# A change to a kernel

A Trainium2 kernel in raw Bass. Each change is traced through the code before it is run; then its result is given, and at the end why.

## The inputs

From the reference program:

~~~python
kernel_name = 'mk_gnn_resnorm_d4_gnn_r8_680c00'
~~~

The reference program's inputs, by name, type and shape:

~~~text
x: float32 [12500, 32]
src: int32 [412500]
dst: int32 [412500]
edge_attr_16: float32 [412500, 16]
edge_attr_3: float32 [412500, 3]
edge_weight: float32 [412500]
L0_gnn_w1a: float32 [48, 96]
L0_gnn_b1a: float32 [96]
L0_gnn_w1b: float32 [96, 96]
L0_gnn_b1b: float32 [96]
L0_gnn_w2a: float32 [128, 48]
L0_gnn_b2a: float32 [48]
L0_gnn_w2b: float32 [48, 32]
L0_gnn_b2b: float32 [32]
L3_gnn_w1: float32 [1, 64]
L3_gnn_b1: float32 [64]
L3_gnn_w2: float32 [64, 384]
L3_gnn_b2: float32 [384]
~~~

## The kernel

This version passes the check below. Parts that the changes do not touch are left out, as marked.

~~~python
import math
import concourse.bass as bass
from concourse import mybir
from contextlib import ExitStack
F32 = mybir.dt.float32
BF16 = mybir.dt.bfloat16
FP8 = mybir.dt.float8e4
I32 = mybir.dt.int32
U8 = mybir.dt.uint8
ALU = mybir.AluOpType
ACT = mybir.ActivationFunctionType
AX = mybir.AxisListType
N, E, D = 12500, 412500, 32
P = 128
NB = (N + P - 1) // P
NPAD = NB * P
LAST = N - (NB - 1) * P
EP = 125
COLS = E // EP
G = 10
GE = G * EP
NG = E // GE
PAIRS = NG // 2
DE, DI, DH = 16, 48, 96
HID = 64
STEPS, ALPHA = 10, 0.1
EPS = 1e-5
CB = 7
CW = CB * P
HW = CW // 2
NCH = NB // CB
HH = 14
HG = NB // HH
PLANE = NCH * HG * P * HH * CW
SPARE = -(-PLANE // (1 << 19)) << 19
DIGITS = 5
BATCH = 30
KPAD = EP * (COLS + 20)
NODE_BITS = 14
DST_MASK = (1 << NODE_BITS) - 1
DIV_CB = (9363, 16)
DIV_HH = (4682, 16)
TESTS = [48, 64, 128, 512, 2048, 8192, 32768, 131072]
NT = len(TESTS)
def view(ap, offset, dims):
    return bass.AP(ap.tensor, ap.offset + offset, [list(ap.ap[0])] + [list(d) for d in dims])
def plane_part(plane, u):
# ... lines 48 to 55 stand in the diff
    ctx = ExitStack()
    with ctx:
        k = Build()
        k.io, k.out = io, out
        def sem(name):
            return ctx.enter_context(nc.semaphore(name))
        def sb(name, shape, dt, stack=ctx):
            return stack.enter_context(nc.sbuf_tensor(name, shape, dt))
        def pb(name, shape, dt, stack):
            return stack.enter_context(nc.psum_tensor(name, shape, dt))
        k.sem, k.sb, k.pb = sem, sb, pb
        def dram(name, shape, dt):
            return nc.dram_tensor(name, shape, dt, kind="Internal").ap()
        k.planes = [dram(f"multiplicity_digit{d}", (SPARE + E, 1), U8) for d in range(DIGITS)]
        k.keys_d = dram("edge_keys", (KPAD + E + KPAD,), I32)
        k.dst_d = dram("dst_float", (E,), F32)
        k.hist_d = dram("src_split", (E, 2), BF16)
        k.xin_d = dram("edge_inputs", (NG, EP, G * DI), F32)
        k.dir_d = dram("edge_directions", (E, 5), F32)
        k.range_d = dram("block_ranges", (2, NG), I32)
        k.x3_d = dram("x_after_layer3", (NPAD, D), F32)
        k.x = sb("x", [P, NB, D], F32)
        k.iota = sb("iota", [P, P], F32)
        k.ident = sb("ident", [P, P], F32)
        k.ctl = sb("ctl", [1, 8], I32)
        k.table = sb("block_table", [1, 2, NG], I32)
        k.small = sb("small", [P, NB, 2], F32)
        with ExitStack() as scatter_data:
            k.index = sb("scatter_index", [EP, COLS], I32, scatter_data)
            k.digit = sb("scatter_digit", [EP, DIGITS, COLS], U8, scatter_data)
            with ExitStack() as s:
                prepare(nc, k, s)
            with ExitStack() as s:
                edge_network(nc, k, s)
        with ExitStack() as s:
            propagate(nc, k, s)
        with ExitStack() as s:
            tensor_messages(nc, k, s)
def prepare(nc, k, s):
    sb, pb, sem, io = k.sb, k.pb, k.sem, k.io
    iota_i = sb("iota_i", [P, 2, P], I32, s)
    pcol = sb("pcol", [P, 1], F32, s)
    dst = sb("dst_i", [EP, COLS], I32, s)
    src = sb("src_i", [EP, COLS], I32, s)
    key = sb("key", [EP, COLS], I32, s)
    ta = sb("ta", [EP, COLS], I32, s)
    tb = sb("tb", [EP, COLS], I32, s)
    near = [sb(f"near_keys{n}", [EP, COLS], I32, s) for n in range(2)]
    zeros = sb("zeros_u8", [P, HH * CW], U8, s)
    minus = view(view(k.digit[:], 0, [[1, DIGITS * COLS]]).bitcast(I32), 0, [[1, KPAD // EP]])
    mult = view(ta[:], 0, [[1, COLS]]).bitcast(F32)
    behind = src[:].bitcast(F32)
    number = dst
    tests = sb("tests", [P, 16], F32, s)
    row = sb("row", [16, 32], F32, s)
    weights = sb("weights", [1, 16], F32, s)
# ... lines 112 to 132 left out
    idx_loaded = [sem(f"idx_loaded{m}") for m in range(2)]
    ea_loaded = [sem(f"ea_loaded{m}") for m in range(2)]
    gathered = [sem(f"gathered{m}") for m in range(2)]
    xin_stored = [sem(f"xin_stored{m}") for m in range(2)]
# ... lines 137 to 140 left out
    with nc.Block() as block:
        @block.sync
        def _(sp):
# ... lines 144 to 158 left out
            sp.dma_start(k.hist_d.rearrange("(p c) t -> p (c t)", p=EP), near[1][:].bitcast(BF16)).then_inc(packed_stored, 16)
            sp.wait_ge(rng_ready, 1)
            sp.dma_start(k.range_d.rearrange("t (p g) -> p t g", g=GR), rng_i[:]).then_inc(rng_stored, 16)
            sp.wait_ge(rng_stored, 16)
            for t in range(2):
                sp.dma_start(k.table[0:1, t, :], k.range_d[t:t + 1, :]).then_inc(rng_back, 16)
            sp.wait_ge(x_loaded, 32)
            sp.wait_ge(rng_back, 32)
            sp.wait_ge(key_stored, 16)
            sp.wait_ge(minus_stored, 32)
            sp.wait_ge(packed_stored, 32)
            for n, far in enumerate(TESTS + [1]):
                if n >= 2:
                    sp.wait_ge(near_used, n - 1)
                sp.dma_start(near[n % 2][:], resident(k.keys_d[KPAD + far:KPAD + far + E])).then_inc(near_loaded[n % 2], 16)
            sp.wait_ge(bound_ready, 1)
            bound = sp.value_load(k.ctl[0:1, 0:1], min_val=2, max_val=E)
            sp.wait_ge(near_used, NT + 1)
            with sp.Fori(1, bound + 1) as far:
                for n in range(2):
                    if n == 0:
                        at = far * -1 + KPAD
                    else:
                        at = far + KPAD
                    sp.wait_ge(near_used, far * 2 + (NT - 2 + n))
                    sp.dma_start(near[n][:], resident(k.keys_d[bass.ds(at, E)])).then_inc(near_loaded[n], 16)
        @block.gpsimd
        def _(pool):
            pool.iota(iota_i[:, 0, :], [[1, P]], base=0, channel_multiplier=0).then_inc(iota_done, 1)
            pool.iota(iota_i[:, 1, 0:1], [[0, 1]], base=0, channel_multiplier=1).then_inc(iota_done, 1)
            pool.wait_ge(dst_used, 1)
            pool.iota(number[:], [[1, COLS]], base=0, channel_multiplier=COLS).then_inc(iota_done, 1)
            def gather(i, m, first):
                n = i + 1
                await_alone(pool, idx_loaded[m], n * 16)
                if not first:
                    await_alone(pool, xin_stored[m], i * 16)
                for j in range(G):
                    pool.indirect_dma_start(xin[m][:, j, 0:D], None, io["x"],
                                            bass.IndirectOffsetOnAxis(idx[m][:, j:j + 1], 0)).then_inc(gathered[m], 16)
            for m in range(2):
                gather(0, m, True)
            with pool.Fori(1, PAIRS) as i:
                for m in range(2):
                    gather(i, m, False)
        @block.scalar
        def _(act):
            def load(i, m):
                act.dma_start(idx[m][:], k.idx_view[bass.ds(i * 2 + m, 1), :, :].rearrange("a p j -> (a p) j")).then_inc(idx_loaded[m], 16)
                act.dma_start(view(ea[m][:], 0, [[1, G * DE]]), ea_view[bass.ds(i * 2 + m, 1), :, :].rearrange("a p j -> (a p) j")).then_inc(ea_loaded[m], 16)
            def group(i, m, first, last):
                if not (last and m == 1):
                    load(i + m, 1 - m)
                if not first:
                    act.wait_ge(xin_stored[m], i * 16)
                act.wait_ge(ea_loaded[m], (i + 1) * 16)
                nc.scalar.copy(xin[m][:, :, D:DI], ea[m][:]).then_inc(ea_copied, 1)
                act.wait_ge(gathered[m], (i + 1) * (16 * G))
                act.wait_ge(ea_copied, i * 2 + (m + 1))
                act.dma_start(k.xin_d[bass.ds(i * 2 + m, 1), :, :].rearrange("a p j -> (a p) j"),
                              view(xin[m][:], 0, [[1, G * DI]])).then_inc(xin_stored[m], 16)
            load(0, 0)
            for m in range(2):
                group(0, m, True, False)
            act.wait_ge(zero_ready, 1)
            with act.Fori(1, NCH * HG + 1) as i:
                for m in range(2):
                    group(i, m, False, False)
                act.dma_start(plane_part(k.planes[0], i - 1), zeros[:]).then_inc(planes_zeroed, 16)
            with act.Fori(NCH * HG + 1, PAIRS - 1) as i:
                for m in range(2):
# ... lines 230 to 232 left out
            for m in range(2):
                act.wait_ge(xin_stored[m], PAIRS * 16)
            act.wait_ge(planes_zeroed, NCH * HG * 16)
        @block.vector
        def _(dve):
# ... lines 238 to 339 left out
            bound = dve.value_load(k.ctl[0:1, 0:1], min_val=2, max_val=E)
# ... lines 341 to 375 left out
            planes = dve.value_load(k.ctl[0:1, 1:2], min_val=1, max_val=DIGITS)
# ... lines 377 to 392 left out
class Visits:
# ... lines 394 to 416 left out
        self.before = dve.alloc_register(f"{self.name}_block_before")
# ... lines 418 to 425 left out
    def blocks(self, eng, g):
        table = self.k.table
        first = eng.value_load(table[0:1, 0, bass.ds(g, 1)], min_val=0, max_val=NB - 1)
        end = eng.value_load(table[0:1, 1, bass.ds(g, 1)], min_val=1, max_val=NB)
        return first, end
    def add(self, dve, v):
        at = dve.snap(self.before, min_val=0, max_val=NB)
        dve.wait_ge(self.product_done, v + 1)
        dve.wait_ge(self.added, v + 1)
        part = self.total[:, bass.ds(at * P, P)]
        self.nc.vector.tensor_tensor(part, part, view(self.ps[:], ((v + 1) % 2) * 512, [[1, P]]), ALU.add).then_inc(self.added, 1)
    def group_dve(self, dve, g, dst):
        first, end = self.blocks(dve, g)
        with dve.Fori(first, end) as b:
            v = dve.snap(self.count, min_val=0, max_val=NG * NB)
# ... lines 441 to 447 left out
    def finish_dve(self, dve):
        self.add(dve, dve.snap(self.count, min_val=0, max_val=NG * NB))
    def group_pe(self, pe, g, rows):
        first, end = self.blocks(pe, g)
        with pe.Fori(first, end):
            v = pe.snap(self.count_pe, min_val=0, max_val=NG * NB)
# ... lines 454 to 485 left out
def edge_network(nc, k, s):
    sb, pb, sem, io = k.sb, k.pb, k.sem, k.io
# ... lines 488 to 502 left out
    w2b = sb("w2b", [DI + 1, D], F32, s)
    stage_i = [sb(f"stage_i{m}", [EP, BATCH], I32, s) for m in range(2)]
    stage_v = [sb(f"stage_v{m}", [EP, BATCH], U8, s) for m in range(2)]
    weights_zero, weights_loaded = sem("e_weights_zero"), sem("e_weights_loaded")
    loaded = [sem(f"e_loaded{m}") for m in range(2)]
    group_read = sem("e_group_read")
    xt_ready, xt_evac, h_ready, h_evac = (sem("e_" + x) for x in ("xt_ready", "xt_evac", "h_ready", "h_evac"))
    hist_ready, hist_done = sem("hist_ready"), sem("hist_done")
    staged = [sem(f"staged{m}") for m in range(2)]
    stored = [sem(f"digits_stored{m}") for m in range(2)]
    cleared, clear_ready = sem("cleared"), sem("clear_ready")
    SUB = [(0, 4), (4, 4), (8, 2)]
    HT = 5
    zeros = sb("e_zeros", [P, CW], U8, s)
    RC = 132
    rel = sb("rel", [EP, RC, 3], F32, s)
    square = sb("rel_square", [EP, RC, 3], F32, s)
    norm = sb("rel_norm", [EP, RC], F32, s)
    unit = sb("rel_unit", [EP, RC, 5], F32, s)
    rel_loaded, unit_stored, unit_ready, norm_ready, root_ready = (sem(x) for x in (
        "rel_loaded", "unit_stored", "unit_ready", "norm_ready", "rel_root_ready"))
    with ExitStack() as q:
        vis = Visits(nc, k, s, q, "e", M1)
        xt_ps = pb("xt_ps", [DI, 3, 512], F32, q)
        h_ps = pb("h_ps", [EP, 2, 512], F32, q)
        hist_ps = pb("hist_ps", [P, NB], F32, q)
        with nc.Block() as block:
            @block.gpsimd
            def _(pool):
                planes = pool.value_load(k.ctl[0:1, 1:2], min_val=1, max_val=DIGITS)
                pool.wait_ge(clear_ready, 1)
                batches = COLS // BATCH
                def store_plane(d):
                    def batch(i, m, first):
                        if not first:
                            await_alone(pool, stored[m], pool.snap(issued[m], min_val=16 * BATCH, max_val=1 << 24))
                        at = (i * 2 + m) * BATCH
                        nc.gpsimd.tensor_copy(stage_i[m][:], k.index[:, bass.ds(at, BATCH)]).then_inc(staged[m], 1)
                        nc.gpsimd.tensor_copy(stage_v[m][:], k.digit[:, d, bass.ds(at, BATCH)]).then_inc(staged[m], 1)
                        pool.reg_add(turns[m], turns[m], 2)
                        await_alone(pool, staged[m], pool.snap(turns[m], min_val=2, max_val=1 << 24))
                        for j in range(BATCH):
                            pool.indirect_dma_start(k.planes[d], bass.IndirectOffsetOnAxis(stage_i[m][:, j:j + 1], 0),
                                                    stage_v[m][:, j:j + 1], None).then_inc(stored[m], 16)
                        pool.reg_add(issued[m], issued[m], 16 * BATCH)
                    for m in range(2):
                        batch(0, m, d == 0)
                    with pool.Fori(1, batches // 2) as i:
                        for m in range(2):
                            batch(i, m, False)
                issued = [pool.alloc_register(f"issued{m}") for m in range(2)]
                turns = [pool.alloc_register(f"turns{m}") for m in range(2)]
                for r in issued + turns:
                    pool.reg_mov(r, 0)
                store_plane(0)
                for d in range(1, DIGITS):
                    with pool.If(planes > d):
                        with pool.Fori(0, NCH * HG * HH) as u:
                            part = k.planes[d][0:PLANE, :].rearrange("(u p n) o -> u p (n o)", p=P, n=CW)[bass.ds(u, 1), :, :]
                            pool.dma_start(part.rearrange("a p n -> (a p) n"), zeros[:]).then_inc(cleared, 16)
                        pool.wait_ge(cleared, NCH * HG * HH * 16 * d)
                        store_plane(d)
                for m in range(2):
                    await_alone(pool, stored[m], pool.snap(issued[m], min_val=16 * BATCH, max_val=1 << 24))
            @block.sync
            def _(sp):
                sp.wait_ge(weights_zero, 1)
                w = [(w1a[0:DI, :], io["L0_gnn_w1a"]), (w1a[DI:DI + 1, :], io["L0_gnn_b1a"].rearrange("(o n) -> o n", o=1)),
                     (w1b[0:DH, 0:DH], io["L0_gnn_w1b"]), (w1b[DH:M1, 0:DH], io["L0_gnn_b1b"].rearrange("(o n) -> o n", o=1)),
                     (w2x[:], io["L0_gnn_w2a"][0:D, :]), (w2g[:], io["L0_gnn_w2a"][D:D + DH, :]),
                     (b2a[:], io["L0_gnn_b2a"].rearrange("(n o) -> n o", o=1)),
                     (w2b[0:DI, :], io["L0_gnn_w2b"]), (w2b[DI:DI + 1, :], io["L0_gnn_b2b"].rearrange("(o n) -> o n", o=1))]
                for to, frm in w:
                    sp.dma_start(to, frm).then_inc(weights_loaded, 16)
                def columns(a, c, width):
                    return a.rearrange("(p e) f -> p (e f)", p=EP)[:, bass.ds(c * (RC * width), RC * width)]
                sp.dma_start(view(rel[:], 0, [[1, RC * 3]]), columns(io["edge_attr_3"], 0, 3)).then_inc(rel_loaded, 16)
                with sp.Fori(1, COLS // RC) as c:
                    sp.wait_ge(unit_ready, c)
                    sp.dma_start(columns(k.dir_d, c - 1, 5), view(unit[:], 0, [[1, RC * 5]])).then_inc(unit_stored, 16)
                    sp.dma_start(view(rel[:], 0, [[1, RC * 3]]), columns(io["edge_attr_3"], c, 3)).then_inc(rel_loaded, 16)
                sp.wait_ge(unit_ready, COLS // RC)
                sp.dma_start(columns(k.dir_d, COLS // RC - 1, 5), view(unit[:], 0, [[1, RC * 5]])).then_inc(unit_stored, 16)
                def load(i, m, first):
                    g = i * 2 + m
                    if not first:
                        sp.wait_ge(group_read, g - 1)
                        sp.wait_ge(xt_ready, g * 3 - 3)
                    def part(a):
                        return a[bass.ds(g, 1), :, :].rearrange("a p c -> (a p) c")
                    sp.dma_start(view(xin[m][:], 0, [[1, G * DI]]), part(k.xin_d)).then_inc(loaded[m], 16)
                    sp.dma_start(dst[m][:], part(k.dst_d.rearrange("(g p c) -> g p c", p=EP, c=G))).then_inc(loaded[m], 16)
                    sp.dma_start(view(split[m][:], 0, [[1, 2 * G]]),
                                 part(k.hist_d.rearrange("(g p c) t -> g p (c t)", p=EP, c=G))).then_inc(loaded[m], 16)
                for m in range(2):
                    load(0, m, True)
                with sp.Fori(1, PAIRS) as i:
                    for m in range(2):
                        load(i, m, False)
                sp.wait_ge(unit_stored, COLS // RC * 16)
            @block.tensor
            def _(pe):
                def group(i, m, first):
                    n = i * 2 + m
                    pe.wait_ge(loaded[m], (i + 1) * 48)
                    for b, (t0, tn) in enumerate(SUB):
                        if not first:
                            await_alone(pe, xt_evac, n * 3 + (b - 2))
                        for t in range(t0, t0 + tn):
                            mm = nc.tensor.transpose(xt_ps[:, b, (t - t0) * EP:(t - t0 + 1) * EP], xin[m][:, t, :],
                                                     k.ident[0:EP, 0:EP])
                        mm.then_inc(xt_ready, 1)
                    for b in range(2):
                        pe.wait_ge(xt_evac, n * 3 + (2 + b))
                        if not first:
                            pe.wait_ge(h_evac, n * 2 + (b - 1))
                        for t in range(HT):
                            mm = nc.tensor.matmul(h_ps[:, b, t * DH:(t + 1) * DH],
                                                  xt[:, m, (b * HT + t) * EP:(b * HT + t + 1) * EP], w1a[:],
                                                  start=True, stop=True)
                        mm.then_inc(h_ready, 1)
                    if not first:
                        pe.wait_ge(h_evac, n * 2)
                        vis.group_pe(pe, n - 1, lambda j: hid[1 - m][:, j, :])
                    pe.wait_ge(hist_ready, n + 1)
                    for j in range(G):
                        mm = nc.tensor.matmul(hist_ps[:], hist_lo[:, j, :], hist_hi[:, j, :], start=False,
                                              stop=False, skip_group_check=True)
                    mm.then_inc(hist_done, 1)
                pe.wait_ge(weights_loaded, 16 * 9)
                vis.start_pe(pe)
                nc.tensor.matmul(hist_ps[:], vis.zero[0:1, :], vis.zero[0:1, 0:NB], start=True, stop=False,
                                 skip_group_check=True)
                group(0, 0, True)
                group(0, 1, False)
                with pe.Fori(1, PAIRS) as i:
                    for m in range(2):
                        group(i, m, False)
                pe.wait_ge(h_evac, 2 * NG)
                vis.group_pe(pe, NG - 1, lambda j: hid[1][:, j, :])
            @block.scalar
            def _(act):
                with act.Fori(0, COLS // RC) as c:
# ... lines 646 to 648 left out
                def group(i, m, first):
                    n = i * 2 + m
                    for b, (t0, tn) in enumerate(SUB):
                        act.wait_ge(xt_ready, n * 3 + (b + 1))
                        nc.scalar.copy(xt[0:DI, m, t0 * EP:(t0 + tn) * EP], xt_ps[:, b, 0:tn * EP]).then_inc(xt_evac, 1)
# ... lines 654 to 701 left out
                       ALU.is_equal).then_inc(hist_ready, 1)
                    vis.group_dve(dve, n, dst[m][:])
                    dve.drain().then_inc(group_read, 1)
                group(0, 0, True)
                group(0, 1, False)
                with dve.Fori(1, PAIRS) as i:
                    for m in range(2):
                        group(i, m, False)
                vis.finish_dve(dve)
                dve.wait_ge(hist_done, NG)
                nc.vector.tensor_copy(view(k.small[:], 1, [[2, NB]]), hist_ps[:])
    node_network(nc, k, vis, w1b, count_row, w2x, w2g, b2a, w2b, s)
HALVES = [(0, 4 * P), (4 * P, CW - 4 * P)]
def node_network(nc, k, vis, w1b, count_row, w2x, w2g, b2a, w2b, s):
    sb, pb, sem = k.sb, k.pb, k.sem
    M1 = DH + 1
    stage = sb("x_stage", [P, CB, D], F32, s)
    x_t = sb("x_t", [D, CW], F32, s)
    agg = sb("agg_t", [M1, CW], F32, s)
    inv = sb("inv_count", [DH, CW], F32, s)
    h2 = sb("h2", [DI + 1, CW], F32, s)
    names = ("staged", "turned", "turned_copied", "sums", "sums_copied", "counts", "mean", "h2", "h2_copied", "out", "taken")
    (staged, turned, turned_copied, sums_ready, sums_copied, counts_ready, mean_ready, h2_ready, h2_copied,
     out_ready, taken) = (sem("n_" + x) for x in names)
    ones_ready = sem("n_ones_ready")
    with ExitStack() as q:
        x_ps = pb("n_x_ps", [D, 2, 512], F32, q)
        a_ps = pb("n_a_ps", [M1, 2, 512], F32, q)
        c_ps = pb("n_c_ps", [DH, 2, 512], F32, q)
        o_ps = pb("n_o_ps", [P, 512], F32, q)
        with nc.Block() as block:
            @block.tensor
            def _(pe):
                def chunk(c, first):
                    await_alone(pe, staged, c + 1)
                    for j in range(CB):
                        mm = nc.tensor.transpose(x_ps[:, j // 4, (j % 4) * P:(j % 4 + 1) * P], stage[:, j, :], k.ident[:])
                    mm.then_inc(turned, 1)
                    for b, (at, n) in enumerate(HALVES):
                        mm = nc.tensor.matmul(a_ps[:, b, 0:n], w1b[:], vis.total[:, bass.ds(c * CW + at, n)], start=True, stop=True)
                    mm.then_inc(sums_ready, 1)
                    pe.wait_ge(sums_copied, c + 1)
                    for b, (at, n) in enumerate(HALVES):
                        mm = nc.tensor.matmul(c_ps[:, b, 0:n], count_row[:], agg[:, at:at + n], start=True, stop=True)
                    mm.then_inc(counts_ready, 1)
                    if not first:
                        pe.wait_ge(taken, c)
                    for j in range(CB):
                        mm = nc.tensor.matmul(o_ps[:, CB * D + j:CB * D + j + 1], agg[:, j * P:(j + 1) * P],
                                              k.ident[0:M1, DH:M1], start=True, stop=True)
                    mm.then_inc(counts_ready, 1)
                    pe.wait_ge(mean_ready, c + 1)
                    pe.wait_ge(turned_copied, c + 1)
                    for b, (at, n) in enumerate(HALVES):
                        nc.tensor.matmul(a_ps[0:DI, b, 0:n], w2g[:], agg[0:DH, at:at + n], start=True, stop=False)
                        mm = nc.tensor.matmul(a_ps[0:DI, b, 0:n], w2x[:], x_t[:, at:at + n], start=False, stop=True)
                    mm.then_inc(h2_ready, 1)
                    pe.wait_ge(h2_copied, c + 1)
                    for j in range(CB):
                        mm = nc.tensor.matmul(o_ps[:, j * D:(j + 1) * D], h2[:, j * P:(j + 1) * P], w2b[:], start=True, stop=True)
                    mm.then_inc(out_ready, 1)
                chunk(0, True)
                with pe.Fori(1, NCH) as c:
                    chunk(c, False)
            @block.scalar
            def _(act):
                act.wait_ge(ones_ready, 1)
                def chunk(c, first):
                    if not first:
                        act.wait_ge(taken, c)
                    nc.scalar.copy(stage[:], k.x[:, bass.ds(c * CB, CB), :]).then_inc(staged, 1)
# ... lines 773 to 803 left out
def propagate(nc, k, s):
    sb, pb, sem = k.sb, k.pb, k.sem
# ... lines 806 to 815 left out
    a_loaded = [sem(f"a_loaded{h}") for h in range(HG)]
    a_used = sem("a_used")
    parts_ready = sem("parts_ready")
# ... lines 819 to 822 left out
    with ExitStack() as q:
        prod = [pb(f"p_prod{m}", [3 * D, 2, 512], F32, q) for m in range(2)]
        back = [pb(f"p_back{m}", [P, CB * D], F32, q) for m in range(2)]
        with nc.Block() as block:
            def each_chunk(eng, u, planes, body):
                with eng.Fori(0, planes) as d:
                    with eng.Fori(0, NCH // 2) as c2:
                        n = eng.snap(u, min_val=0, max_val=passes * DIGITS * NCH)
                        body(n, d, c2)
                        eng.reg_add(u, u, 1)
            @block.sync
            def _(sp):
                planes = sp.value_load(k.ctl[0:1, 1:2], min_val=1, max_val=DIGITS)
                u = sp.alloc_register("pairs_sp")
                sp.reg_mov(u, 0)
                def load_plane(d):
                    with sp.Fori(0, NCH // 2) as c2:
                        n = sp.snap(u, min_val=0, max_val=passes * DIGITS * NCH)
                        for m in range(2):
                            for h in range(HG):
                                sp.wait_ge(a_used, n * (2 * HG) + (HG * m + h + 1))
                                sp.dma_start(view(slots[h][:], 0, [[1, HH * CW]]),
                                             plane_part(k.planes[d], c2 * (2 * HG) + (m * HG + h))).then_inc(a_loaded[h], 16)
                        sp.reg_add(u, u, 1)
                with sp.Fori(0, passes):
                    load_plane(0)
                    for d in range(1, DIGITS):
                        with sp.If(planes > d):
                            load_plane(d)
                sp.wait_ge(x_ready, 1)
                sp.dma_start(k.x3_d.rearrange("(b p) f -> p b f", p=P), k.x[:]).then_inc(x_stored, 16)
                sp.wait_ge(x_stored, 16)
            @block.tensor
            def _(pe):
                planes = pe.value_load(k.ctl[0:1, 1:2], min_val=1, max_val=DIGITS)
                u = pe.alloc_register("pairs_pe")
                pe.reg_mov(u, 0)
                pe.sem_inc(a_used, HG)
                pe.sem_inc(summed, 2)
                def body(n, d, c2):
                    for m in range(2):
                        pe.wait_ge(product_copied, n * 2 + (m + 1))
                        for h in range(HG):
                            await_alone(pe, a_loaded[h], n * 32 + 16 * (m + 1))
                            for j in range(HH):
                                for w in range(2):
                                    mm = nc.tensor.matmul(prod[m][:, w, 0:HW], parts[:, h * HH + j, :],
                                                          slots[h][:, j, w * HW:(w + 1) * HW].bitcast(FP8),
                                                          start=(h == 0 and j == 0), stop=(h == HG - 1 and j == HH - 1))
                            mm.then_inc(a_used, 1)
                        pe.drain().then_inc(product_ready, 1)
                    for m in range(2):
                        pe.wait_ge(product_copied, n * 2 + (m + 3))
                        pe.wait_ge(taken, n * 2 + (m + 1))
                        for j in range(CB):
                            mm = nc.tensor.matmul(back[m][:, j * D:(j + 1) * D], turned[:, m, j * P:(j + 1) * P],
                                                  select[:, bass.ds(d * D, D)], start=True, stop=True)
                        mm.then_inc(summed, 1)
                with pe.Fori(0, passes) as p:
                    await_alone(pe, parts_ready, p + 1)
                    each_chunk(pe, u, planes, body)
            @block.scalar
            def _(act):
                planes = act.value_load(k.ctl[0:1, 1:2], min_val=1, max_val=DIGITS)
                u = act.alloc_register("pairs_act")
                act.reg_mov(u, 0)
                act.sem_inc(product_copied, 2)
                layer_norm(nc, None, act, k, k.x, None, mean, var, (norm_in, norm_out), 1)
                act.wait_ge(norm_in, 2)
                nc.scalar.sqrt(norms[:], norms[:]).then_inc(norm_out, 1)
                def body(n, d, c2):
                    for m in range(2):
                        act.wait_ge(product_ready, n * 2 + (m + 1))
                        act.wait_ge(summed, n * 2 + (m + 1))
                        nc.scalar.copy(view(turned[:], m * CW, [[HW, 2], [1, HW]]),
                                       view(prod[m][:], 0, [[512, 2], [1, HW]])).then_inc(product_copied, 1)
                with act.Fori(0, STEPS):
                    each_chunk(act, u, planes, body)
                layer_norm(nc, None, act, k, k.x, None, mean, var, (norm_in, norm_out), 3)
                each_chunk(act, u, planes, body)
                layer_norm(nc, None, act, k, k.x, None, mean, var, (norm_in, norm_out), 4)
            @block.vector
            def _(dve):
                tt, ts = nc.vector.tensor_tensor, nc.vector.tensor_scalar
                planes = dve.value_load(k.ctl[0:1, 1:2], min_val=1, max_val=DIGITS)
                u = dve.alloc_register("pairs_dve")
                dve.reg_mov(u, 0)
                dve.sem_inc(taken, 2)
                for r in range(3):
                    for d in range(DIGITS):
                        ts(select[r * D:(r + 1) * D, d * D:(d + 1) * D], k.ident[r * D:(r + 1) * D, r * D:(r + 1) * D],
                           float(16 ** d), None, ALU.mult)
                norm = lambda turn: layer_norm(nc, dve, None, k, k.x, f, mean, var, (norm_in, norm_out), turn)
                of_src = view(norms[:], 1, [[2, NB], [0, D]])
                of_dst = view(norms[:], 0, [[2, NB], [0, D]])
                def split():
# ... lines 919 to 926 left out
                    dve.drain().then_inc(parts_ready, 1)
# ... lines 928 to 964 left out
def tensor_messages(nc, k, s):
    sb, pb, sem, io = k.sb, k.pb, k.sem, k.io
# ... lines 967 to 976 left out
    idx = [sb(f"m_idx{m}", [EP, G], I32, s) for m in range(2)]
    src = [sb(f"m_src{m}", [EP, G, D], F32, s) for m in range(2)]
    dst = [sb(f"m_dst{m}", [EP, G], F32, s) for m in range(2)]
    unit = [sb(f"m_unit{m}", [EP, G, 5], F32, s) for m in range(2)]
    fs = sb("f0_s", [EP, G, 2 * U], F32, s)
    small = sb("m_small", [EP, G, 3 * U], F32, s)
    pa = sb("products_a", [EP, G, 2 * U, 2 * U], F32, s)
    pbb = sb("products_b", [EP, G, 2 * U, 3 * U], F32, s)
    qa = sb("sums_a", [EP, G, 2 * U], F32, s)
    qb = sb("sums_b", [EP, G, U, 3], F32, s)
    q1 = sb("sums_1", [EP, G, U, 5], F32, s)
    msg = [sb(f"message{m}", [EP, G, 4 * U], F32, s) for m in range(2)]
    stage = sb("m_stage", [D, CW], F32, s)
    scratch = sb("m_scratch", [P, NB, D], F32, s)
    mean, var = sb("m_mean", [P, NB], F32, s), sb("m_var", [P, NB], F32, s)
    w_loaded, w_ready = sem("m_w_loaded"), sem("m_w_ready")
    loaded = [sem(f"m_loaded{m}") for m in range(2)]
    idx_loaded = [sem(f"m_idx_loaded{m}") for m in range(2)]
    gathered = [sem(f"m_gathered{m}") for m in range(2)]
    hid_ready, r_ready, r_used = sem("m_hid_ready"), sem("m_r_ready"), sem("m_r_used")
    msg_ready, features_used, group_read = sem("m_msg_ready"), sem("m_features_used"), sem("m_group_read")
    staged, turned_s, taken = sem("m_staged"), sem("m_turned"), sem("m_taken")
    norm_in, norm_out = sem("m_ln_in"), sem("m_ln_out")
    out_ready, out_stored = sem("m_out_ready"), sem("m_out_stored")
    RB = 2
    NBAT = G // RB
    with ExitStack() as q:
        vis = Visits(nc, k, s, q, "m", D)
        r_ps = pb("radial_ps", [EP, 2, RB, 512], F32, q)
        o_ps = pb("m_out_ps", [P, CB * D], F32, q)
        with nc.Block() as block:
            @block.gpsimd
            def _(pool):
                def gather(i, m, first):
                    await_alone(pool, idx_loaded[m], (i + 1) * 16)
                    if not first:
                        await_alone(pool, features_used, i * 2 + (m - 1))
                    for j in range(G):
                        pool.indirect_dma_start(src[m][:, j, :], None, k.x3_d,
                                                bass.IndirectOffsetOnAxis(idx[m][:, j:j + 1], 0)).then_inc(gathered[m], 16)
                for m in range(2):
                    gather(0, m, True)
                with pool.Fori(1, PAIRS) as i:
                    for m in range(2):
                        gather(i, m, False)
            @block.sync
            def _(sp):
                sp.dma_start(raw[0:HID, :], io["L3_gnn_w2"]).then_inc(w_loaded, 16)
                sp.dma_start(raw[HID:HID + 1, :], io["L3_gnn_b2"].rearrange("(o n) -> o n", o=1)).then_inc(w_loaded, 16)
                sp.dma_start(w1[:, 0:1], io["L3_gnn_w1"].rearrange("o n -> n o")).then_inc(w_loaded, 16)
                sp.dma_start(w1[:, 1:2], io["L3_gnn_b1"].rearrange("(n o) -> n o", o=1)).then_inc(w_loaded, 16)
                def load(i, m, first):
                    g = i * 2 + m
                    if not first:
                        sp.wait_ge(gathered[m], i * (16 * G))
                    sp.dma_start(idx[m][:], k.idx_view[bass.ds(g, 1), :, :].rearrange("a p j -> (a p) j")).then_inc(idx_loaded[m], 16)
                    if not first:
                        sp.wait_ge(group_read, g - 1)
                        sp.wait_ge(hid_ready, g - 1)
                    part = lambda a: a[bass.ds(g, 1), :, :].rearrange("a p c -> (a p) c")
                    sp.dma_start(edge_w[m][:], bass.AP(io["edge_weight"].tensor, g * GE, [[0, HID], [1, GE]])).then_inc(loaded[m], 16)
                    sp.dma_start(dst[m][:], part(k.dst_d.rearrange("(g p c) -> g p c", p=EP, c=G))).then_inc(loaded[m], 16)
                    sp.dma_start(view(unit[m][:], 0, [[1, 5 * G]]),
                                 part(k.dir_d.rearrange("(g p c) t -> g p (c t)", p=EP, c=G))).then_inc(loaded[m], 16)
                for m in range(2):
                    load(0, m, True)
                with sp.Fori(1, PAIRS) as i:
                    for m in range(2):
                        load(i, m, False)
                sp.wait_ge(out_ready, 1)
                full = (NB - 1) * P
# ... lines 1048 to 1051 left out
            def _(act):
# ... lines 1053 to 1063 left out
                with act.Fori(1, PAIRS) as i:
                    for m in range(2):
                        group(i, m, False)
                act.wait_ge(msg_ready, NG + 1)
                with act.Fori(0, NCH) as c:
                    act.wait_ge(taken, c + 1)
                    nc.scalar.copy(stage[:], vis.total[:, bass.ds(c * CW, CW)]).then_inc(staged, 1)
                layer_norm(nc, None, act, k, k.x, None, mean, var, (norm_in, norm_out), 1)
            @block.tensor
            def _(pe):
                pe.wait_ge(w_ready, 2)
                vis.start_pe(pe)
                def radial(n, m, batches, first):
                    pe.wait_ge(hid_ready, n + 1)
                    for b in batches:
                        half = (m * NBAT + b) % 2
                        if not (first and b < 2):
                            pe.wait_ge(r_used, n * NBAT + (b - 1))
                        for t in range(RB):
                            mm = nc.tensor.matmul(r_ps[:, half, t, 0:RD], hid[m][:, b * RB + t, :], w2[:], start=True, stop=True)
                        mm.then_inc(r_ready, 1)
                def sums(n, m):
                    pe.wait_ge(msg_ready, n + 1)
                    vis.group_pe(pe, n, lambda j: msg[m][:, j, :])
                radial(0, 0, range(NBAT), True)
                def group(n, m):
                    radial(n, m, range(2), False)
                    sums(n - 1, 1 - m)
                    radial(n, m, range(2, NBAT), False)
                group(1, 1)
                with pe.Fori(1, PAIRS) as i:
                    for m in range(2):
                        group(i * 2 + m, m)
                sums(NG - 1, 1)
                with pe.Fori(0, NCH) as c:
                    await_alone(pe, staged, c + 1)
                    for j in range(CB):
                        mm = nc.tensor.transpose(o_ps[:, j * D:(j + 1) * D], stage[:, j * P:(j + 1) * P], k.ident[0:D, 0:D])
                    mm.then_inc(turned_s, 1)
            @block.vector
            def _(dve):
                tt, ts, red = nc.vector.tensor_tensor, nc.vector.tensor_scalar, nc.vector.tensor_reduce
                for a in hid:
                    nc.vector.memset(a[:], 1.0)
                dve.drain().then_inc(w_ready, 1)
                dve.wait_ge(w_loaded, 64)
                s1 = norm1 * c1 / math.sqrt(3)
                k2 = norm1 * c2 / math.sqrt(10)
                uv = lambda at, step: view(raw[:], at, [[step * U, U], [step, U]])
                for block_at, frm, scale in ((0, uv(0, 1), norm0 * y0), (U, uv(U * U, 1), norm0 * c1 / math.sqrt(3)),
                                             (2 * U * U, uv(2 * U * U, 1), s1), (2 * U * U + U, uv(3 * U * U + 2, 3), k2)):
                    ts(view(w2[:], block_at, [[2 * U, U], [1, U]]), frm, scale, None, ALU.mult)
                for part, scale in ((0, norm1 * y0 / math.sqrt(3)), (1, norm1 * c1 / math.sqrt(6))):
                    ts(view(w2[:], 4 * U * U + part * U * U, [[U, U], [1, U]]), uv(3 * U * U + part, 3), scale, None, ALU.mult)
                dve.drain()
                r0 = view(w2[:], 4 * U * U, [[U, U], [1, U]])
                nc.vector.scalar_tensor_tensor(r0, uv(3 * U * U + 2, 3), -k2 / 3, r0, ALU.mult, ALU.add)
                vis.start_dve(dve)
                dve.drain().then_inc(w_ready, 1)
                def group(i, m, first):
                    n = i * 2 + m
                    dve.drain()
                    dve.wait_ge(loaded[m], (i + 1) * 48)
                    dve.wait_ge(gathered[m], (i + 1) * (16 * G))
                    f1 = view(src[m][:], U, [[D, G], [3, U], [1, 3]])
                    r_o = lambda at: view(unit[m][:], at, [[5, G], [0, U], [1, 3]])
                    small3 = view(small[:], 0, [[3 * U, G], [3, U], [1, 3]])
                    tt(small3, f1, r_o(0), ALU.mult)
                    nc.vector.tensor_copy(fs[:, :, 0:U], src[m][:, :, 0:U])
                    dve.drain()
                    red(fs[:, :, U:2 * U], small3, AX.X, ALU.add)
# ... lines 1135 to 1147 left out
                    dve.drain().then_inc(features_used, 1)
# ... lines 1149 to 1179 left out
                dve.sem_inc(taken, 1)
# ... lines 1181 to 1204 left out
~~~

## The check

Each version is built for the chip and then run in the instruction-level simulator with its race detector on. The run must end, and the outputs must be finite and agree with the reference within bounds. A version can fail by a data race, a semaphore race, a deadlock, NaN or inf, wrong values, a read of memory that it has not written, or a refusal by the build. The simulator fills memory that was never written with NaN and refuses most reads of bytes that still belong to an earlier tile. The race detector takes semaphore waits and drains, with what follows from them, as order. Queue order serves between TensorE's matmuls and transposes, except in the row-tile case below; on another engine it does not order a compute instruction's write after an earlier compute instruction's read, whatever the distance. It also counts as data races, when nothing orders them, two engines on one PSUM bank and 32-partition quadrant, reads included; two matmuls from different row tiles of one tiling mode into one bank and quadrant; and two Pool instructions in which different Q7 cores both read or both write the same 16 partitions, the cores being counted from each operand's start partition. A wait on an engine's compute instruction covers its earlier compute instructions. Most reads of SBUF or PSUM bytes last written under another tensor's name are refused, padding included.

## Change 1, to the kernel above

~~~diff
--- before.py
+++ after.py
@@ -48,8 +48,9 @@
     parts = plane[0:PLANE, :].rearrange("(u p n) o -> u p (n o)", u=NCH * HG, p=P)
     return parts[bass.ds(u, 1), :, :].rearrange("a p n -> (a p) n")
 def await_alone(eng, sem, value):
+    value = eng.snap(value)
+    eng.wait_ge(sem, 1)
     eng.wait_ge(sem, value)
-    eng.wait_ge(sem, 1)
 class Build:
     pass
 def build(nc, io, out):
~~~

### Trace

1. There is one hunk, in `await_alone`. It adds `value = eng.snap(value)` and swaps the two waits. Before, `wait_ge(sem, value)` ran first and `wait_ge(sem, 1)` after it; now the wait for 1 runs first. No buffer, bank, shape or index changes. The printed callers wait on `idx_loaded`, `xin_stored`, `stored`, `staged`, `xt_evac`, `n_staged`, `a_loaded`, `parts_ready`, `m_idx_loaded`, `features_used` and `m_staged`.

2. Could the wait for 1 block where the old one did not? That needs a target below 1. `xt_evac` uses `n * 3 + (b - 2)`, whose smallest value, at n=1, b=0, is 1. `features_used` uses `i * 2 + (m - 1)`, which gives 1 at i=1, m=0. `xin_stored[m]` uses `i * 16` from i=1, so 16. `a_loaded[h]` starts at 0+16, `parts_ready` at p+1=1, and `stored[m]` at `16 * BATCH` = 480. Every target is at least 1, so any state that satisfies the second wait satisfies the first. No new deadlock arises.

3. Does the snap read the right number? `snap` turns the register into a value at that program point. In `batch`, `pool.reg_add(turns[m], turns[m], 2)` precedes the snap, and the outer call snaps that result again before any rewrite. The number stays 2, 4 and so on. For `gather(0, m, True)` the argument is the integer 16, and for `chunk(0, True)` it is 1. How `snap` treats a plain integer or an unbounded expression is not printed, and the Trainium skill does not say. This remains a build risk, with no printed line that proves a refusal.

4. Is the order of memory accesses weaker? The full-value wait still comes before the protected instruction: before `indirect_dma_start`, before the transposes into `xt_ps`, and before the matmul on `slots[h]`. All data edges survive. What changes is that the register-valued wait is now adjacent to the guarded instruction, where the constant 1 used to be. Plain register waits already precede fp32 matmuls (`pe.wait_ge(h_evac, ...)`) and DMAs (`act.wait_ge(ea_copied, ...)`), but the printed transposes and indirect DMAs with register targets use the helper. Whether such an instruction accepts the wait beside it cannot be settled from these lines.

5. Is the wait for 1 itself well defined? Formerly it ran after the full target had been met, so nothing still pending could decide it. Now it runs while increments are in flight, so each semaphore needs its first increments examined.
 - `idx_loaded[m]`: one load is outstanding at first, so a single DMA meets it.
 - `staged[m]`: two Pool copies come in queue order, and the first meets 1.
 - `xt_evac`, `parts_ready`, `features_used`: engine increments on one queue.
 - `a_loaded[h]`: the first load reaches 16, and the next load into the slot waits for `a_used`, whose increment comes from the matmuls that waited for the first. One is in flight.

6. `stored[m]` is different. In `store_plane(0)`, `batch(0, m, True)` issues 30 indirect DMAs (`for j in range(BATCH)`), each with `.then_inc(stored[m], 16)`, and nothing waits between them. `issued[m]` becomes 480. At `Fori` trip i=1, m=0, `batch(1, 0, False)` calls `await_alone(pool, stored[0], 480)`. Nothing before this waits on `stored[0]`. The first wait is now `stored[0] >= 1` with 30 unfinished DMAs, and any of their increments can meet it.

7. Does issue order on the Pool queue close that? The DMA page of the Trainium skill says that DMAs through the same engine are not ordered in completion, and only the full count shows that the data landed. So the 30 increments are mutually unordered. The old order began at 480, which is the sum of all 30 and can be met only once all have arrived. On a middle trip, i=2, the target is 960 and the count already exceeds 1, so the constant wait is decided. Trip i=1 is the exposed one, for m=0 and again for m=1. The following wait for 480 repairs the data order, but not the ambiguity of the earlier wait.

8. Do other printed places wait on part of an unordered set? `sp.wait_ge(rng_back, 32)`, `cleared` with its whole product, `gathered[m]` with `(i + 1) * (16 * G)` and `planes_zeroed` at the end all take full sums. The new wait is the only partial one found.

9. Weighing: values, data order and progress hold. The fault found is the early `stored[m] >= 1` in `edge_network`, met by any of 30 unordered DMA completions, which fits a semaphore race. Less certain rivals are a build refusal over `snap` of an integer or over a register wait placed beside an indirect DMA or transpose, and a pass if the detector orders one queue's DMA increments. The forecast is a semaphore race.

Verdict before the run: it fails with a semaphore race (chance of passing: 33 in 100).

### Result

The version failed with a semaphore race.

~~~text
SemaphoreRace: Pool (I-140) waits for semaphore $125 idx_loaded0 >= 1, which can be met part-way through Activation (I-286) (incremented it to 16): on hardware the wait may pass before all of it has landed.
~~~

## Why change 1 failed

Another version passed the same check. Against the failing version (the hunks that bear on the fault; 10 others are left out):

~~~diff
--- before.py
+++ after.py
@@ -47,10 +47,9 @@
 def plane_part(plane, u):
     parts = plane[0:PLANE, :].rearrange("(u p n) o -> u p (n o)", u=NCH * HG, p=P)
     return parts[bass.ds(u, 1), :, :].rearrange("a p n -> (a p) n")
-def await_alone(eng, sem, value):
-    value = eng.snap(value)
-    eng.wait_ge(sem, 1)
+def await_alone(eng, passed, sem, value):
     eng.wait_ge(sem, value)
+    eng.sem_inc(passed, 1)
 class Build:
     pass
 def build(nc, io, out):
~~~

The reordered helper runs `eng.wait_ge(sem, 1)` first. In `gather(0, 0, True)` Pool therefore waits `idx_loaded[0]` >= 1, while the scalar queue's `load(0, 0)` increments it with `.then_inc(idx_loaded[m], 16)`. The DMA page of the Trainium skill says those 16 arrive as separate +1 writes, or as an immediate 16 − k followed by +1s, and that only the full 16 means the data landed. A threshold of 1 can be met inside that one DMA. The message states this as a rule: the wait "can be met part-way through" the increment to 16.

In the kernel before the change, `eng.wait_ge(sem, value)` came first with value 16, so the later wait for 1 was already met in full.

In the repair, hunk 1 deletes the wait for 1 and puts `eng.sem_inc(passed, 1)` after the full wait. That cures it, since no wait on a partial count remains in the helper.

The first wait may indeed pass early on a chip. The full wait for 16 still stands between it and the gather, though, so by the printed code no stale index is read: only the checker objects. That is reasoned from the code, not run on a chip.

The trace in hindsight. The outcome was right, but by the wrong semaphore: steps 6 and 7 decided on `stored[m]` and its 30 DMAs, while the fault is met earlier and needs only one DMA. Step 5 is false: "one load is outstanding at first, so a single DMA meets it". That DMA's increment of 16 lands in parts, so 1 is met inside it; `a_loaded[h]`, cleared with "One is in flight", has the same fault. Step 8 is false: "The new wait is the only partial one found". `idx_loaded`, `xin_stored` and `a_loaded` are also tested at 1 against increments of 16. The `stored[m]` race is likely, not run; the passing version lacks it. Step 3's doubt over `snap` of an integer and step 4's over the adjacent wait are settled as far as the build, which accepted both.

To carry over. When waits on a DMA semaphore are reordered or lowered, check each threshold that is reached first against the full multiple of 16: below it, even one DMA in flight makes the wait a semaphore race for the checker, unless increments that the engine has already waited for meet it.
